# A change to a kernel

A Trainium2 kernel in Tile for eight cores. Each change is traced through the code before it is run; then its result is given, and at the end why.

## The inputs

From the reference program:

~~~python
kernel_name = 'mk_decoder_postln_d1_seqx_r4_e05b19'
~~~

The reference program's inputs, by name, type and shape, before any split over the cores:

~~~text
x: bfloat16 [16, 256, 256]
ctx_1024: bfloat16 [16, 256, 256]
L0_attn_w_attn: bfloat16 [256, 288]
L0_attn_w_proj: bfloat16 [256, 256]
L0_xattn_Wq: bfloat16 [256, 256]
L0_xattn_Wkv: bfloat16 [256, 512]
L0_xattn_Wproj: bfloat16 [256, 256]
L0_xattn_q_gamma: bfloat16 [16]
L0_xattn_k_gamma: bfloat16 [16]
L0_ffn_weights: bfloat16 [256, 256]
L0_ffn_scale: bfloat16 [256]
L0_ffn_bias: bfloat16 [256]
~~~

## The kernel

This version passes the check below.

~~~python
import concourse.bass as bass
from concourse import mybir
from concourse.libnrt import (
    PhysicalAddress,
    get_dma_mask_from_physical,
    logical_to_physical_core_id,
)
F32 = mybir.dt.float32
BF = mybir.dt.bfloat16
AF = mybir.ActivationFunctionType
OP = mybir.AluOpType
AX = mybir.AxisListType
P = 128
D = 256
H = 16
HD = 16
NB = 2
def input_shard_spec():
    return {
        "x": (("core_a", "core_b", "hbm"), None, None),
        "ctx_1024": (("core_a", "core_b", "hbm"), None, None),
    }
def kernel(tc, ins, outs):
    nc = tc.nc
    out = outs[0]
    nc.scalar.preload_act_table_set("natural_log_exp_and_others")
    with tc.sbuf_pool(name="const", bufs=1) as cp, tc.sbuf_pool(
        name="work", bufs=4
    ) as wp, tc.sbuf_pool(name="pp", bufs=8) as pp, tc.psum_pool(
        name="ps", bufs=2
    ) as ps, tc.psum_pool(name="po", bufs=2) as po, tc.psum_pool(name="pm", bufs=2) as pm:
        every = cp.tile([P, 8, 4, D], BF, name="every")
        nc.vector.memset(every[:], 0.0)
        with tc.collective(
            replica_groups=[list(range(8))], shared_outs=[every[:]], sems=4
        ) as cc:
            body(tc, nc, ins, out, cc, every, cp, wp, pp, ps, po, pm)
def body(tc, nc, ins, out, cc, every, cp, wp, pp, ps, po, pm):
    x_sb = cp.tile([P, 4, D], BF, name="x_sb")
    xv = ins["x"].rearrange("b (t p) d -> p (b t) d", p=P)
    w_qkv = cp.tile([P, 2, 288], BF, name="w_qkv")
    c_sb = cp.tile([P, 4, D], BF, name="c_sb")
    cv = ins["ctx_1024"].rearrange("b (t p) d -> p (b t) d", p=P)
    w_p1 = cp.tile([P, 2, D], BF, name="w_p1")
    w_q2 = cp.tile([P, 2, D], BF, name="w_q2")
    w_kv2 = cp.tile([P, 2, 2 * D], BF, name="w_kv2")
    w_p2 = cp.tile([P, 2, D], BF, name="w_p2")
    w_f = cp.tile([P, 2, D], BF, name="w_f")
    g2 = cp.tile([1, 2, HD], BF, name="g2")
    f_sc = cp.tile([1, D], BF, name="f_sc")
    f_b = cp.tile([1, D], BF, name="f_b")
    def wload(eng, t, nm):
        eng.dma_start(out=t[:], in_=ins[nm].rearrange("(c p) n -> p c n", p=P))
    def row(eng, dst, nm):
        eng.dma_start(out=dst, in_=ins[nm].rearrange("(o d) -> o d", o=1))
    nc.sync.dma_start(out=x_sb[:, 0:2, :], in_=xv[:, 0:2, :])
    wload(nc.scalar, w_qkv, "L0_attn_w_attn")
    nc.sync.dma_start(out=x_sb[:, 2:4, :], in_=xv[:, 2:4, :])
    nc.scalar.dma_start(out=c_sb[:], in_=cv[:])
    wload(nc.sync, w_kv2, "L0_xattn_Wkv")
    row(nc.sync, g2[:, 0, :], "L0_xattn_q_gamma")
    row(nc.scalar, g2[:, 1, :], "L0_xattn_k_gamma")
    wload(nc.sync, w_p1, "L0_attn_w_proj")
    wload(nc.sync, w_q2, "L0_xattn_Wq")
    wload(nc.sync, w_f, "L0_ffn_weights")
    wload(nc.sync, w_p2, "L0_xattn_Wproj")
    row(nc.sync, f_sc[:], "L0_ffn_scale")
    row(nc.sync, f_b[:], "L0_ffn_bias")
    ident = cp.tile([P, P], BF, name="ident")
    nc.gpsimd.memset(ident[:], 1.0)
    nc.gpsimd.affine_select(
        out=ident[:], in_=ident[:], pattern=[[-1, P]], compare_op=OP.is_equal,
        fill=0.0, base=0, channel_multiplier=1,
    )
    blk8 = cp.tile([P, 8], F32, name="blk8")
    nc.gpsimd.memset(blk8[:], 1.0)
    nc.gpsimd.affine_select(
        out=blk8[:], in_=blk8[:], pattern=[[-16, 8]], compare_op=OP.is_ge,
        fill=0.0, base=0, channel_multiplier=1,
    )
    nc.gpsimd.affine_select(
        out=blk8[:], in_=blk8[:], pattern=[[16, 8]], compare_op=OP.is_ge,
        fill=0.0, base=15, channel_multiplier=-1,
    )
    meo = cp.tile([P, 2], F32, name="meo")
    b8 = blk8[:].rearrange("p (j e) -> p e j", e=2)
    nc.vector.tensor_reduce(out=meo[:], in_=b8, axis=AX.X, op=OP.add)
    blkc = cp.tile([P, 2, H], BF, name="blkc")
    nc.vector.memset(blkc[:], 0.0)
    for c in range(2):
        nc.vector.tensor_scalar(
            out=blkc[:, c, 8 * c : 8 * c + 8], in0=blk8[:], scalar1=1.0 / HD,
            scalar2=None, op0=OP.mult,
        )
    ones = cp.tile([1, P], BF, name="ones")
    nc.vector.memset(ones[:], 1.0)
    one32 = cp.tile([1, 1], F32, name="one32")
    nc.vector.memset(one32[:], 1.0)
    mhalf = cp.tile([P, 1], F32, name="mhalf")
    nc.vector.memset(mhalf[:], -0.5)
    eps6 = cp.tile([P, 1], F32, name="eps6")
    nc.vector.memset(eps6[:], 1e-6)
    wk_rep = cp.tile([P, 2, P], BF, name="wk_rep")
    for c in range(2):
        nc.vector.tensor_copy(
            out=wk_rep[:, c, :].rearrange("p (j d) -> p j d", d=HD),
            in_=w_qkv[:, c, 256:272].unsqueeze(1).to_broadcast([P, 8, HD]),
        )
    def mm_tile():
        return pm.tile([P, 512], F32, name="mm", tag="mm")
    def mm_tile_bf():
        return pm.tile([P, 1024], BF, name="mmb", tag="mm")
    def transposed(srcs, dst, evac):
        tp = mm_tile_bf()
        n = len(srcs)
        v = tp[:, 0 : 2 * n * P].rearrange("p (c n) -> p c n", c=2)
        for t, src in enumerate(srcs):
            for c in range(2):
                nc.tensor.transpose(
                    v[:, c, t * P : (t + 1) * P], src[:, c * P : (c + 1) * P], ident[:]
                )
        evac(out=dst, in_=v)
    def proj_T(w, c0, srcT, n):
        qp = mm_tile()
        qv = qp[:, 0 : 2 * n].rearrange("p (c n) -> p c n", c=2)
        for c in range(2):
            for k in range(2):
                nc.tensor.matmul(
                    qv[:, c, :], lhsT=w[:, k, c0 + c * P : c0 + (c + 1) * P],
                    rhs=srcT[:, k, :], start=(k == 0), stop=(k == 1),
                )
        return qv
    qT1, ke1, ko1, v1 = {}, {}, {}, {}
    def self_proj(b):
        xT = cp.tile([P, 2, 256], BF, name=f"xT{b}")
        transposed([x_sb[:, 2 * b + i, :] for i in range(2)], xT[:], nc.vector.tensor_copy)
        kp = mm_tile()
        for k in range(2):
            nc.tensor.matmul(
                kp[:, 0:256], lhsT=wk_rep[:, k, :], rhs=xT[:, k, :],
                start=(k == 0), stop=(k == 1),
            )
        ke = cp.tile([P, 256], BF, name=f"ke1{b}")
        ko = cp.tile([P, 256], BF, name=f"ko1{b}")
        nc.vector.tensor_scalar(out=ke[:], in0=kp[:, 0:256], scalar1=meo[:, 0:1], scalar2=None, op0=OP.mult)
        nc.vector.tensor_scalar(out=ko[:], in0=kp[:, 0:256], scalar1=meo[:, 1:2], scalar2=None, op0=OP.mult)
        qv = proj_T(w_qkv, 0, xT, 256)
        q = cp.tile([P, 2, 256], BF, name=f"qT1{b}")
        nc.scalar.copy(out=q[:], in_=qv)
        vp = mm_tile()
        for tt in range(2):
            for k in range(2):
                nc.tensor.matmul(
                    vp[:, tt * 16 : tt * 16 + 16], lhsT=xT[:, k, tt * P : (tt + 1) * P],
                    rhs=w_qkv[:, k, 272:288], start=(k == 0), stop=(k == 1),
                )
        v = cp.tile([P, 2, 17], BF, name=f"v1{b}")
        nc.gpsimd.memset(v[:], 1.0)
        nc.vector.tensor_copy(
            out=v[:, :, 0:16], in_=vp[:, 0:32].rearrange("p (t d) -> p t d", t=2)
        )
        qT1[b], ke1[b], ko1[b], v1[b] = q, ke, ko, v
    def rms_rstd(srcT, nt, tag):
        sq = wp.tile([P, 2, nt * P], BF, name="sq", tag="sq" + tag)
        nc.gpsimd.tensor_tensor(out=sq[:], in0=srcT, in1=srcT, op=OP.mult)
        sp = mm_tile()
        for tt in range(nt):
            for c in range(2):
                nc.tensor.matmul(
                    sp[:, tt * 16 : tt * 16 + 16], lhsT=sq[:, c, tt * P : (tt + 1) * P],
                    rhs=blkc[:, c, :], start=(c == 0), stop=(c == 1),
                )
        lnv = wp.tile([P, nt * H], F32, name="lnv", tag="lnv" + tag)
        nc.scalar.activation(out=lnv[:], in_=sp[:, 0 : nt * H], func=AF.Ln, bias=eps6[:])
        rs = wp.tile([P, nt * H], BF, name="rs", tag="rs" + tag)
        nc.scalar.activation(out=rs[:], in_=lnv[:], func=AF.Exp, scale=-0.5)
        rx = wp.tile([P, nt, 2, P], BF, name="rx", tag="rx" + tag)
        nc.gpsimd.tensor_copy(
            out=rx[:].rearrange("p t c (h d) -> p (t c h) d", d=HD),
            in_=rs[:].unsqueeze(2).to_broadcast([P, nt * H, HD]),
        )
        rp = mm_tile()
        rv = rp[:, 0 : 2 * nt * P].rearrange("p (c n) -> p c n", c=2)
        for tt in range(nt):
            for c in range(2):
                nc.tensor.matmul(
                    rv[:, c, tt * P : (tt + 1) * P], lhsT=rx[:, tt, c, :], rhs=ident[:],
                    start=True, stop=True,
                )
        return rv
    gmeo = cp.tile([P, 2], F32, name="gmeo")
    def gamma_prep():
        grow = cp.tile([1, 8, HD], F32, name="grow")
        gpr = cp.tile([1, HD], F32, name="gpr")
        nc.vector.tensor_tensor(out=gpr[:], in0=g2[:, 0, :], in1=g2[:, 1, :], op=OP.mult)
        nc.vector.tensor_copy(out=grow[:], in_=gpr[:].unsqueeze(1).to_broadcast([1, 8, HD]))
        gp = mm_tile()
        nc.tensor.matmul(
            gp[:, 0:1], lhsT=grow[:].rearrange("o j d -> o (j d)"), rhs=one32[:],
            start=True, stop=True,
        )
        gcol = cp.tile([P, 1], F32, name="gcol")
        nc.vector.tensor_copy(out=gcol[:], in_=gp[:, 0:1])
        nc.vector.tensor_scalar(
            out=gmeo[:], in0=meo[:], scalar1=gcol[:], scalar2=None, op0=OP.mult
        )
    ke2, ko2, v2 = {}, {}, {}
    def ctx_side(b):
        cT = cp.tile([P, 2, 256], BF, name=f"cT{b}")
        transposed([c_sb[:, 2 * b + i, :] for i in range(2)], cT[:], nc.vector.tensor_copy)
        kv = proj_T(w_kv2, 0, cT, 256)
        ksb = wp.tile([P, 2, 256], BF, name="ksb", tag="ksb")
        nc.vector.tensor_copy(out=ksb[:], in_=kv)
        rv = rms_rstd(ksb[:], 2, "k")
        kh = wp.tile([P, 2, 256], BF, name="kh", tag="kh")
        nc.vector.tensor_tensor(out=kh[:], in0=ksb[:], in1=rv, op=OP.mult)
        ke = cp.tile([P, 2, 256], BF, name=f"ke2{b}")
        ko = cp.tile([P, 2, 256], BF, name=f"ko2{b}")
        nc.vector.tensor_scalar(out=ke[:], in0=kh[:], scalar1=gmeo[:, 0:1], scalar2=None, op0=OP.mult)
        nc.vector.tensor_scalar(out=ko[:], in0=kh[:], scalar1=gmeo[:, 1:2], scalar2=None, op0=OP.mult)
        v = cp.tile([P, 2, H, 17], BF, name=f"v2{b}")
        nc.gpsimd.memset(v[:], 1.0)
        vp = mm_tile()
        for tt in range(2):
            for k in range(2):
                nc.tensor.matmul(
                    vp[:, tt * 256 : tt * 256 + 256], lhsT=cT[:, k, tt * P : (tt + 1) * P],
                    rhs=w_kv2[:, k, 256:512], start=(k == 0), stop=(k == 1),
                )
        nc.vector.tensor_copy(
            out=v[:, :, :, 0:16], in_=vp[:].rearrange("p (t h d) -> p t h d", t=2, d=HD)
        )
        ke2[b], ko2[b], v2[b] = ke, ko, v
    wfT = cp.tile([P, 2, D], BF, name="wfT")
    def ffn_prep():
        sp = mm_tile()
        for c in range(2):
            nc.tensor.matmul(
                sp[:, c : c + 1], lhsT=f_sc[:, c * P : (c + 1) * P], rhs=ones[:, 0:1],
                start=True, stop=True,
            )
        fsc32 = cp.tile([P, 2], F32, name="fsc32")
        nc.vector.tensor_copy(out=fsc32[:], in_=sp[:, 0:2])
        ws = cp.tile([P, 2, D], BF, name="ws")
        nc.vector.tensor_scalar(
            out=ws[:], in0=w_f[:], scalar1=0.0, scalar2=2.0, op0=OP.is_ge, op1=OP.mult
        )
        ws2 = cp.tile([P, 2, D], BF, name="ws2")
        for c in range(2):
            nc.vector.tensor_scalar(
                out=ws2[:, c, :], in0=ws[:, c, :], scalar1=1.0, scalar2=fsc32[:, c : c + 1],
                op0=OP.subtract, op1=OP.mult,
            )
        transposed([ws2[:, 0, :], ws2[:, 1, :]], wfT[:], nc.vector.tensor_copy)
    def ln_apply(r, dst):
        st = wp.tile([P, 6], F32, name="st", tag="st")
        nc.vector.bn_stats(out=st[:], in_=r)
        mv = wp.tile([P, 2], F32, name="mv", tag="mv")
        nc.vector.bn_aggr(out=mv[:], in_=st[:])
        rstd = wp.tile([P, 1], F32, name="rstd", tag="rstd")
        ve = wp.tile([P, 1], F32, name="ve", tag="ve")
        nc.vector.tensor_scalar(
            out=ve[:], in0=mv[:, 1:2], scalar1=1e-5, scalar2=None, op0=OP.add
        )
        nc.gpsimd.tensor_tensor(out=rstd[:], in0=ve[:], in1=mhalf[:], op=OP.pow)
        nc.vector.tensor_scalar(
            out=dst, in0=r, scalar1=mv[:, 0:1], scalar2=rstd[:], op0=OP.subtract, op1=OP.mult
        )
    x1 = [cp.tile([P, D], BF, name=f"x1_{t}") for t in range(4)]
    x2 = [cp.tile([P, D], BF, name=f"x2_{t}") for t in range(4)]
    out_sb = cp.tile([P, 4, D], BF, name="out_sb")
    def finish(o, t, w_p, res, dst):
        ov = o[:, 0 : H * 17].rearrange("p (h e) -> p h e", e=17)
        linv = wp.tile([P, H], F32, name="linv", tag="linv")
        nc.vector.reciprocal(out=linv[:], in_=ov[:, :, 16])
        y = wp.tile([P, D], BF, name="y", tag="y")
        nc.vector.tensor_tensor(
            out=y[:].rearrange("p (h d) -> p h d", d=HD), in0=ov[:, :, 0:16],
            in1=linv[:].unsqueeze(2).to_broadcast([P, H, HD]), op=OP.mult,
        )
        yT = wp.tile([P, 2, P], BF, name="yT", tag="yT")
        transposed([y[:]], yT[:], nc.vector.tensor_copy)
        pr = mm_tile()
        nc.tensor.matmul(pr[:, 0:D], lhsT=ident[:], rhs=res, start=True, stop=False)
        for k in range(2):
            nc.tensor.matmul(
                pr[:, 0:D], lhsT=yT[:, k, :], rhs=w_p[:, k, :], start=False, stop=(k == 1)
            )
        ln_apply(pr[:, 0:D], dst)
    def attention(qt, kts, q, ke, ko, vx, causal):
        o = po.tile([P, 512], F32, name="o", tag="o")
        n = 0
        for kt in kts:
            for g in range(2):
                s = ps.tile([P, 2, 4, P], F32, name="s", tag="s")
                for c in range(2):
                    for e in range(2):
                        for jj in range(2):
                            rows = slice(64 * g + 32 * jj, 64 * g + 32 * jj + 32)
                            nc.tensor.matmul(
                                s[:, jj, 2 * c + e, :],
                                lhsT=(ke, ko)[e](c)[rows, kt * P : (kt + 1) * P],
                                rhs=q(c, rows), start=True, stop=True,
                                tile_position=(rows.start, 0),
                            )
                p = pp.tile([P, 2, 4, P], BF, name="p", tag="p")
                nc.scalar.activation(out=p[:], in_=s[:], func=AF.Exp, scale=0.25)
                if causal and kt == qt:
                    pv = p[:].rearrange("p j a n -> p (j a) n")
                    nc.gpsimd.affine_select(
                        out=pv, in_=pv, pattern=[[0, 8], [1, P]],
                        compare_op=OP.is_ge, fill=0.0, base=0, channel_multiplier=-1,
                    )
                for jj in range(2):
                    for c in range(2):
                        for e in range(2):
                            h = 8 * c + 2 * (2 * g + jj) + e
                            nc.tensor.matmul(
                                o[:, h * 17 : h * 17 + 17], lhsT=p[:, jj, 2 * c + e, :],
                                rhs=vx(kt, h), start=(n == 0),
                                stop=(kt == kts[-1] and n >= 16 * (len(kts) - 1)),
                                skip_group_check=True,
                            )
                            n += 1
        return o
    def self_att(b, qt):
        return attention(
            qt, [0] if qt == 0 else [1, 0],
            lambda c, rows: qT1[b][rows, c, qt * P : (qt + 1) * P],
            lambda c: ke1[b], lambda c: ko1[b], lambda kt, h: v1[b][:, kt, :], True,
        )
    qh = {}
    def x_prep(t):
        x1T = wp.tile([P, 2, P], BF, name="x1T", tag="x1T")
        transposed([x1[t][:]], x1T[:], nc.vector.tensor_copy)
        qv = proj_T(w_q2, 0, x1T, P)
        qsb = wp.tile([P, 2, P], BF, name="qsb", tag="qsb")
        nc.vector.tensor_copy(out=qsb[:], in_=qv)
        rv = rms_rstd(qsb[:], 1, "q")
        q = cp.tile([P, 2, P], BF, name=f"qh{t}")
        nc.vector.tensor_tensor(out=q[:], in0=qsb[:], in1=rv, op=OP.mult)
        qh[t] = q
    def cross_att(b, qt):
        t = 2 * b + qt
        return attention(
            qt, [0, 1], lambda c, rows: qh[t][rows, c, :],
            lambda c: ke2[b][:, c, :], lambda c: ko2[b][:, c, :],
            lambda kt, h: v2[b][:, kt, h, :], False,
        )
    def ffn(t):
        x2T = wp.tile([P, 2, P], BF, name="x2T", tag="x2T")
        transposed([x2[t][:]], x2T[:], nc.vector.tensor_copy)
        yp = mm_tile()
        nc.tensor.matmul(yp[:, 0:D], lhsT=ones[:], rhs=f_b[:], start=True, stop=False)
        for k in range(2):
            nc.tensor.matmul(
                yp[:, 0:D], lhsT=x2T[:, k, :], rhs=wfT[:, k, :], start=False, stop=(k == 1)
            )
        z = wp.tile([P, D], BF, name="z", tag="z")
        nc.vector.tensor_scalar(
            out=z[:], in0=yp[:, 0:D], scalar1=100.0, scalar2=-100.0, op0=OP.min, op1=OP.max
        )
        r = wp.tile([P, D], F32, name="r", tag="r")
        nc.vector.tensor_tensor(out=r[:], in0=z[:], in1=x2[t][:], op=OP.add)
        ln_apply(r[:], out_sb[:, t, :])
    ov = out.rearrange("(r b) (t p) d -> p r (b t) d", r=8, p=P)
    def send(t):
        for arm in tc.SwitchCoreId([mybir.EngineType.Pool], n=256):
            rank = arm.logical % 8
            node = arm.node_id_4
            phys0 = logical_to_physical_core_id(arm.logical - rank, node, trn_type="TRN2")
            pa = PhysicalAddress.from_phys(phys0, node_id=node)
            if rank == 0:
                cc.wait_entry_barrier(synchronizes=[every[:, :, t, :]])
                n = 0
                for r in range(1, 8):
                    ps_ = logical_to_physical_core_id(arm.logical + r, node, trn_type="TRN2")
                    n += bin(get_dma_mask_from_physical(ps_, phys0)).count("1")
                cc.wait_inc(cc.sems[t], n, acquire=[every[:, :, t, :]])
            else:
                mask = get_dma_mask_from_physical(int(arm) % 128, phys0)
                cc.remote_dma(
                    every[:, rank, t, :], out_sb[:, t, :], remote_sem=cc.sems[t],
                    pid=pa.pnc, routing_id=pa.rid, dma_engine_mask=mask,
                )
        nc.sync.dma_start(out=ov[:, 0, t, :], in_=out_sb[:, t, :])
        nc.sync.dma_start(out=ov[:, 1:8, t, :], in_=every[:, 1:8, t, :])
    def fin1(b, qt, o):
        t = 2 * b + qt
        finish(o, t, w_p1, x_sb[:, t, :], x1[t][:])
        x_prep(t)
    def fin2(b, qt, o):
        t = 2 * b + qt
        finish(o, t, w_p2, x1[t][:], x2[t][:])
        ffn(t)
    self_proj(0)
    o00 = self_att(0, 0)
    o01 = self_att(0, 1)
    fin1(0, 0, o00)
    self_proj(1)
    fin1(0, 1, o01)
    gamma_prep()
    ctx_side(0)
    o10 = self_att(1, 0)
    fin1(1, 0, o10)
    o11 = self_att(1, 1)
    fin1(1, 1, o11)
    ctx_side(1)
    ffn_prep()
    for t in range(4):
        b, qt = t // 2, t % 2
        o = cross_att(b, qt)
        fin2(b, qt, o)
        send(t)
~~~

## The check

Each version is built for the chip and then run in the instruction-level simulator with its race detector on. The run must end, and the outputs must be finite and agree with the reference within bounds. A version can fail by a data race, a semaphore race, a deadlock, NaN or inf, wrong values, a read of memory that it has not written, or a refusal by the build. The simulator fills memory that was never written with NaN and refuses most reads of bytes that still belong to an earlier tile. Tile gives a tile its slot at its first write; tiles of one tag take their slots in the order in which the code first writes them, while other ready work may be reordered; a deadlock over slots is found when the kernel is built.

## Change 1, to the kernel above

~~~diff
--- before.py
+++ after.py
@@ -28,13 +28,18 @@
         name="work", bufs=4
     ) as wp, tc.sbuf_pool(name="pp", bufs=8) as pp, tc.psum_pool(
         name="ps", bufs=2
-    ) as ps, tc.psum_pool(name="po", bufs=2) as po, tc.psum_pool(name="pm", bufs=2) as pm:
+    ) as ps, tc.psum_pool(name="po", bufs=1) as po, tc.psum_pool(name="pm", bufs=3) as pm:
         every = cp.tile([P, 8, 4, D], BF, name="every")
-        nc.vector.memset(every[:], 0.0)
         with tc.collective(
             replica_groups=[list(range(8))], shared_outs=[every[:]], sems=4
         ) as cc:
-            body(tc, nc, ins, out, cc, every, cp, wp, pp, ps, po, pm)
+            with tc.manual_schedule(
+                engines={
+                    mybir.EngineType.PE, mybir.EngineType.Activation,
+                    mybir.EngineType.DVE, mybir.EngineType.Pool,
+                }
+            ):
+                body(tc, nc, ins, out, cc, every, cp, wp, pp, ps, po, pm)
 def body(tc, nc, ins, out, cc, every, cp, wp, pp, ps, po, pm):
     x_sb = cp.tile([P, 4, D], BF, name="x_sb")
     xv = ins["x"].rearrange("b (t p) d -> p (b t) d", p=P)
@@ -82,9 +87,10 @@
         out=blk8[:], in_=blk8[:], pattern=[[16, 8]], compare_op=OP.is_ge,
         fill=0.0, base=15, channel_multiplier=-1,
     )
-    meo = cp.tile([P, 2], F32, name="meo")
-    b8 = blk8[:].rearrange("p (j e) -> p e j", e=2)
-    nc.vector.tensor_reduce(out=meo[:], in_=b8, axis=AX.X, op=OP.add)
+    mk4 = cp.tile([P, 4], F32, name="mk4")
+    nc.vector.tensor_reduce(
+        out=mk4[:], in_=blk8[:].rearrange("p (a j) -> p j a", a=2), axis=AX.X, op=OP.add
+    )
     blkc = cp.tile([P, 2, H], BF, name="blkc")
     nc.vector.memset(blkc[:], 0.0)
     for c in range(2):
@@ -92,6 +98,8 @@
             out=blkc[:, c, 8 * c : 8 * c + 8], in0=blk8[:], scalar1=1.0 / HD,
             scalar2=None, op0=OP.mult,
         )
+    mean_w = cp.tile([P, P], BF, name="mean_w")
+    nc.vector.memset(mean_w[:], 1.0 / D)
     ones = cp.tile([1, P], BF, name="ones")
     nc.vector.memset(ones[:], 1.0)
     one32 = cp.tile([1, 1], F32, name="one32")
@@ -100,12 +108,6 @@
     nc.vector.memset(mhalf[:], -0.5)
     eps6 = cp.tile([P, 1], F32, name="eps6")
     nc.vector.memset(eps6[:], 1e-6)
-    wk_rep = cp.tile([P, 2, P], BF, name="wk_rep")
-    for c in range(2):
-        nc.vector.tensor_copy(
-            out=wk_rep[:, c, :].rearrange("p (j d) -> p j d", d=HD),
-            in_=w_qkv[:, c, 256:272].unsqueeze(1).to_broadcast([P, 8, HD]),
-        )
     def mm_tile():
         return pm.tile([P, 512], F32, name="mm", tag="mm")
     def mm_tile_bf():
@@ -130,39 +132,59 @@
                     rhs=srcT[:, k, :], start=(k == 0), stop=(k == 1),
                 )
         return qv
-    qT1, ke1, ko1, v1 = {}, {}, {}, {}
+    qT1, k1, v1, xT = {}, {}, {}, {}
+    for b in range(NB):
+        v1[b] = cp.tile([P, 2, 17], BF, name=f"v1{b}")
+        nc.gpsimd.memset(v1[b][:], 1.0)
+    v2 = {}
+    for b in range(NB):
+        v2[b] = cp.tile([P, 2, H, 17], BF, name=f"v2{b}")
+        nc.gpsimd.memset(v2[b][:], 1.0)
+    wk_rep = cp.tile([P, 2, P], BF, name="wk_rep")
+    nc.scalar.copy(
+        out=wk_rep[:].rearrange("p c (j d) -> p c j d", d=HD),
+        in_=w_qkv[:, :, 256:272].unsqueeze(2).to_broadcast([P, 2, 8, HD]),
+    )
     def self_proj(b):
-        xT = cp.tile([P, 2, 256], BF, name=f"xT{b}")
-        transposed([x_sb[:, 2 * b + i, :] for i in range(2)], xT[:], nc.vector.tensor_copy)
+        x_ = cp.tile([P, 2, 256], BF, name=f"xT{b}")
+        xT[b] = x_
+        transposed([x_sb[:, 2 * b + i, :] for i in range(2)], x_[:], nc.vector.tensor_copy)
+        yield
         kp = mm_tile()
         for k in range(2):
             nc.tensor.matmul(
-                kp[:, 0:256], lhsT=wk_rep[:, k, :], rhs=xT[:, k, :],
-                start=(k == 0), stop=(k == 1),
-            )
-        ke = cp.tile([P, 256], BF, name=f"ke1{b}")
-        ko = cp.tile([P, 256], BF, name=f"ko1{b}")
-        nc.vector.tensor_scalar(out=ke[:], in0=kp[:, 0:256], scalar1=meo[:, 0:1], scalar2=None, op0=OP.mult)
-        nc.vector.tensor_scalar(out=ko[:], in0=kp[:, 0:256], scalar1=meo[:, 1:2], scalar2=None, op0=OP.mult)
-        qv = proj_T(w_qkv, 0, xT, 256)
+                kp[:, 0:256],
+                lhsT=wk_rep[:, k, :],
+                rhs=x_[:, k, :], start=(k == 0), stop=(k == 1),
+            )
+        kk = cp.tile([P, 4, 256], BF, name=f"k1{b}")
+        ksb = wp.tile([P, 256], BF, name="k1sb", tag="k1sb")
+        nc.vector.tensor_copy(out=ksb[:], in_=kp[:, 0:256])
+        for j in range(4):
+            nc.vector.tensor_scalar(
+                out=kk[:, j, :], in0=ksb[:], scalar1=mk4[:, j : j + 1], scalar2=None, op0=OP.mult
+            )
+        yield
+        qv = proj_T(w_qkv, 0, x_, 256)
         q = cp.tile([P, 2, 256], BF, name=f"qT1{b}")
         nc.scalar.copy(out=q[:], in_=qv)
+        yield
         vp = mm_tile()
         for tt in range(2):
             for k in range(2):
                 nc.tensor.matmul(
-                    vp[:, tt * 16 : tt * 16 + 16], lhsT=xT[:, k, tt * P : (tt + 1) * P],
+                    vp[:, tt * 16 : tt * 16 + 16], lhsT=x_[:, k, tt * P : (tt + 1) * P],
                     rhs=w_qkv[:, k, 272:288], start=(k == 0), stop=(k == 1),
                 )
-        v = cp.tile([P, 2, 17], BF, name=f"v1{b}")
-        nc.gpsimd.memset(v[:], 1.0)
         nc.vector.tensor_copy(
-            out=v[:, :, 0:16], in_=vp[:, 0:32].rearrange("p (t d) -> p t d", t=2)
-        )
-        qT1[b], ke1[b], ko1[b], v1[b] = q, ke, ko, v
-    def rms_rstd(srcT, nt, tag):
+            out=v1[b][:, :, 0:16], in_=vp[:, 0:32].rearrange("p (t d) -> p t d", t=2)
+        )
+        qT1[b], k1[b] = q, kk
+    def square(src, nt, tag):
         sq = wp.tile([P, 2, nt * P], BF, name="sq", tag="sq" + tag)
-        nc.gpsimd.tensor_tensor(out=sq[:], in0=srcT, in1=srcT, op=OP.mult)
+        nc.gpsimd.tensor_tensor(out=sq[:], in0=src, in1=src, op=OP.mult)
+        return sq
+    def rms_rs(sq, nt, bias, tag):
         sp = mm_tile()
         for tt in range(nt):
             for c in range(2):
@@ -171,14 +193,18 @@
                     rhs=blkc[:, c, :], start=(c == 0), stop=(c == 1),
                 )
         lnv = wp.tile([P, nt * H], F32, name="lnv", tag="lnv" + tag)
-        nc.scalar.activation(out=lnv[:], in_=sp[:, 0 : nt * H], func=AF.Ln, bias=eps6[:])
         rs = wp.tile([P, nt * H], BF, name="rs", tag="rs" + tag)
-        nc.scalar.activation(out=rs[:], in_=lnv[:], func=AF.Exp, scale=-0.5)
         rx = wp.tile([P, nt, 2, P], BF, name="rx", tag="rx" + tag)
-        nc.gpsimd.tensor_copy(
-            out=rx[:].rearrange("p t c (h d) -> p (t c h) d", d=HD),
-            in_=rs[:].unsqueeze(2).to_broadcast([P, nt * H, HD]),
-        )
+        def act():
+            nc.scalar.activation(out=lnv[:], in_=sp[:, 0 : nt * H], func=AF.Ln, bias=bias)
+            nc.scalar.activation(out=rs[:], in_=lnv[:], func=AF.Exp, scale=-0.5)
+            nc.gpsimd.tensor_copy(
+                out=rx[:].rearrange("p t c (h d) -> p (t c h) d", d=HD),
+                in_=rs[:].unsqueeze(2).to_broadcast([P, nt * H, HD]),
+            )
+        late.append(act)
+        return rx
+    def rms_spread(rx, nt):
         rp = mm_tile()
         rv = rp[:, 0 : 2 * nt * P].rearrange("p (c n) -> p c n", c=2)
         for tt in range(nt):
@@ -188,12 +214,13 @@
                     start=True, stop=True,
                 )
         return rv
-    gmeo = cp.tile([P, 2], F32, name="gmeo")
+    gmk = cp.tile([P, 4], F32, name="gmk")
     def gamma_prep():
         grow = cp.tile([1, 8, HD], F32, name="grow")
         gpr = cp.tile([1, HD], F32, name="gpr")
         nc.vector.tensor_tensor(out=gpr[:], in0=g2[:, 0, :], in1=g2[:, 1, :], op=OP.mult)
         nc.vector.tensor_copy(out=grow[:], in_=gpr[:].unsqueeze(1).to_broadcast([1, 8, HD]))
+        yield
         gp = mm_tile()
         nc.tensor.matmul(
             gp[:, 0:1], lhsT=grow[:].rearrange("o j d -> o (j d)"), rhs=one32[:],
@@ -202,24 +229,18 @@
         gcol = cp.tile([P, 1], F32, name="gcol")
         nc.vector.tensor_copy(out=gcol[:], in_=gp[:, 0:1])
         nc.vector.tensor_scalar(
-            out=gmeo[:], in0=meo[:], scalar1=gcol[:], scalar2=None, op0=OP.mult
-        )
-    ke2, ko2, v2 = {}, {}, {}
+            out=gmk[:], in0=mk4[:], scalar1=gcol[:], scalar2=None, op0=OP.mult
+        )
+    k2 = {}
     def ctx_side(b):
         cT = cp.tile([P, 2, 256], BF, name=f"cT{b}")
         transposed([c_sb[:, 2 * b + i, :] for i in range(2)], cT[:], nc.vector.tensor_copy)
+        yield
         kv = proj_T(w_kv2, 0, cT, 256)
         ksb = wp.tile([P, 2, 256], BF, name="ksb", tag="ksb")
         nc.vector.tensor_copy(out=ksb[:], in_=kv)
-        rv = rms_rstd(ksb[:], 2, "k")
-        kh = wp.tile([P, 2, 256], BF, name="kh", tag="kh")
-        nc.vector.tensor_tensor(out=kh[:], in0=ksb[:], in1=rv, op=OP.mult)
-        ke = cp.tile([P, 2, 256], BF, name=f"ke2{b}")
-        ko = cp.tile([P, 2, 256], BF, name=f"ko2{b}")
-        nc.vector.tensor_scalar(out=ke[:], in0=kh[:], scalar1=gmeo[:, 0:1], scalar2=None, op0=OP.mult)
-        nc.vector.tensor_scalar(out=ko[:], in0=kh[:], scalar1=gmeo[:, 1:2], scalar2=None, op0=OP.mult)
-        v = cp.tile([P, 2, H, 17], BF, name=f"v2{b}")
-        nc.gpsimd.memset(v[:], 1.0)
+        sq = square(ksb[:], 2, "k")
+        yield
         vp = mm_tile()
         for tt in range(2):
             for k in range(2):
@@ -228,10 +249,23 @@
                     rhs=w_kv2[:, k, 256:512], start=(k == 0), stop=(k == 1),
                 )
         nc.vector.tensor_copy(
-            out=v[:, :, :, 0:16], in_=vp[:].rearrange("p (t h d) -> p t h d", t=2, d=HD)
-        )
-        ke2[b], ko2[b], v2[b] = ke, ko, v
+            out=v2[b][:, :, :, 0:16], in_=vp[:].rearrange("p (t h d) -> p t h d", t=2, d=HD)
+        )
+        yield
+        rx = rms_rs(sq, 2, eps6[:], "k")
+        yield
+        yield
+        rv = rms_spread(rx, 2)
+        kh = wp.tile([P, 2, 256], BF, name="kh", tag="kh")
+        nc.vector.tensor_tensor(out=kh[:], in0=ksb[:], in1=rv, op=OP.mult)
+        kk = cp.tile([P, 4, 2, 256], BF, name=f"k2{b}")
+        k2[b] = kk
+        for j in range(4):
+            (nc.vector if j < 3 else nc.gpsimd).tensor_scalar(
+                out=kk[:, j, :, :], in0=kh[:], scalar1=gmk[:, j : j + 1], scalar2=None, op0=OP.mult
+            )
     wfT = cp.tile([P, 2, D], BF, name="wfT")
+    wqc = cp.tile([P, 2, D], BF, name="wqc")
     def ffn_prep():
         sp = mm_tile()
         for c in range(2):
@@ -251,8 +285,20 @@
                 out=ws2[:, c, :], in0=ws[:, c, :], scalar1=1.0, scalar2=fsc32[:, c : c + 1],
                 op0=OP.subtract, op1=OP.mult,
             )
+        yield
         transposed([ws2[:, 0, :], ws2[:, 1, :]], wfT[:], nc.vector.tensor_copy)
-    def ln_apply(r, dst):
+    def center_prep():
+        mp = mm_tile()
+        for k in range(2):
+            nc.tensor.matmul(
+                mp[:, 0:D], lhsT=mean_w[:], rhs=w_q2[:, k, :], start=(k == 0), stop=(k == 1)
+            )
+        for k in range(2):
+            nc.vector.tensor_tensor(
+                out=wqc[:, k, :], in0=w_q2[:, k, :], in1=mp[:, 0:D], op=OP.subtract
+            )
+        yield
+    def ln_stats(r):
         st = wp.tile([P, 6], F32, name="st", tag="st")
         nc.vector.bn_stats(out=st[:], in_=r)
         mv = wp.tile([P, 2], F32, name="mv", tag="mv")
@@ -263,13 +309,16 @@
             out=ve[:], in0=mv[:, 1:2], scalar1=1e-5, scalar2=None, op0=OP.add
         )
         nc.gpsimd.tensor_tensor(out=rstd[:], in0=ve[:], in1=mhalf[:], op=OP.pow)
+        return mv, ve, rstd
+    def ln_apply(r, mv, rstd, dst):
         nc.vector.tensor_scalar(
             out=dst, in0=r, scalar1=mv[:, 0:1], scalar2=rstd[:], op0=OP.subtract, op1=OP.mult
         )
     x1 = [cp.tile([P, D], BF, name=f"x1_{t}") for t in range(4)]
     x2 = [cp.tile([P, D], BF, name=f"x2_{t}") for t in range(4)]
     out_sb = cp.tile([P, 4, D], BF, name="out_sb")
-    def finish(o, t, w_p, res, dst):
+    qh = {}
+    def normalised(o):
         ov = o[:, 0 : H * 17].rearrange("p (h e) -> p h e", e=17)
         linv = wp.tile([P, H], F32, name="linv", tag="linv")
         nc.vector.reciprocal(out=linv[:], in_=ov[:, :, 16])
@@ -278,94 +327,56 @@
             out=y[:].rearrange("p (h d) -> p h d", d=HD), in0=ov[:, :, 0:16],
             in1=linv[:].unsqueeze(2).to_broadcast([P, H, HD]), op=OP.mult,
         )
-        yT = wp.tile([P, 2, P], BF, name="yT", tag="yT")
-        transposed([y[:]], yT[:], nc.vector.tensor_copy)
+        return y
+    def project(yT, w_p, res):
         pr = mm_tile()
         nc.tensor.matmul(pr[:, 0:D], lhsT=ident[:], rhs=res, start=True, stop=False)
         for k in range(2):
             nc.tensor.matmul(
                 pr[:, 0:D], lhsT=yT[:, k, :], rhs=w_p[:, k, :], start=False, stop=(k == 1)
             )
-        ln_apply(pr[:, 0:D], dst)
-    def attention(qt, kts, q, ke, ko, vx, causal):
-        o = po.tile([P, 512], F32, name="o", tag="o")
-        n = 0
-        for kt in kts:
-            for g in range(2):
-                s = ps.tile([P, 2, 4, P], F32, name="s", tag="s")
-                for c in range(2):
-                    for e in range(2):
-                        for jj in range(2):
-                            rows = slice(64 * g + 32 * jj, 64 * g + 32 * jj + 32)
-                            nc.tensor.matmul(
-                                s[:, jj, 2 * c + e, :],
-                                lhsT=(ke, ko)[e](c)[rows, kt * P : (kt + 1) * P],
-                                rhs=q(c, rows), start=True, stop=True,
-                                tile_position=(rows.start, 0),
-                            )
-                p = pp.tile([P, 2, 4, P], BF, name="p", tag="p")
-                nc.scalar.activation(out=p[:], in_=s[:], func=AF.Exp, scale=0.25)
-                if causal and kt == qt:
-                    pv = p[:].rearrange("p j a n -> p (j a) n")
-                    nc.gpsimd.affine_select(
-                        out=pv, in_=pv, pattern=[[0, 8], [1, P]],
-                        compare_op=OP.is_ge, fill=0.0, base=0, channel_multiplier=-1,
-                    )
-                for jj in range(2):
-                    for c in range(2):
-                        for e in range(2):
-                            h = 8 * c + 2 * (2 * g + jj) + e
-                            nc.tensor.matmul(
-                                o[:, h * 17 : h * 17 + 17], lhsT=p[:, jj, 2 * c + e, :],
-                                rhs=vx(kt, h), start=(n == 0),
-                                stop=(kt == kts[-1] and n >= 16 * (len(kts) - 1)),
-                                skip_group_check=True,
-                            )
-                            n += 1
-        return o
-    def self_att(b, qt):
-        return attention(
-            qt, [0] if qt == 0 else [1, 0],
-            lambda c, rows: qT1[b][rows, c, qt * P : (qt + 1) * P],
-            lambda c: ke1[b], lambda c: ko1[b], lambda kt, h: v1[b][:, kt, :], True,
-        )
-    qh = {}
-    def x_prep(t):
-        x1T = wp.tile([P, 2, P], BF, name="x1T", tag="x1T")
-        transposed([x1[t][:]], x1T[:], nc.vector.tensor_copy)
-        qv = proj_T(w_q2, 0, x1T, P)
+        return pr[:, 0:D]
+    def self_chain(t, o):
+        y = normalised(o)
+        yield
+        yT = wp.tile([P, 2, P], BF, name="yT", tag="yT")
+        transposed([y[:]], yT[:], nc.vector.tensor_copy)
+        yield
+        b, qt = t // 2, t % 2
+        rp = mm_tile()
+        rv = rp[:, 0:256].rearrange("p (c n) -> p c n", c=2)
+        for c in range(2):
+            nc.tensor.matmul(
+                rv[:, c, :], lhsT=ident[:], rhs=xT[b][:, c, qt * P : (qt + 1) * P],
+                start=True, stop=False,
+            )
+            for k in range(2):
+                nc.tensor.matmul(
+                    rv[:, c, :], lhsT=w_p1[:, k, c * P : (c + 1) * P], rhs=yT[:, k, :],
+                    start=False, stop=(k == 1),
+                )
+        rT = wp.tile([P, 2, P], BF, name="rT", tag="rT")
+        nc.vector.tensor_copy(out=rT[:], in_=rv)
+        yield
+        qv = proj_T(wqc, 0, rT, P)
+        r = project(yT, w_p1, x_sb[:, t, :])
         qsb = wp.tile([P, 2, P], BF, name="qsb", tag="qsb")
         nc.vector.tensor_copy(out=qsb[:], in_=qv)
-        rv = rms_rstd(qsb[:], 1, "q")
+        sq = square(qsb[:], 1, "q")
+        mv, ve, rstd = ln_stats(r)
+        eb = wp.tile([P, 1], F32, name="eb", tag="eb")
+        nc.vector.tensor_scalar(out=eb[:], in0=ve[:], scalar1=1e-6, scalar2=None, op0=OP.mult)
+        yield
+        rx = rms_rs(sq, 1, eb[:], "q")
+        ln_apply(r, mv, rstd, x1[t][:])
+        yield
+        rv2 = rms_spread(rx, 1)
         q = cp.tile([P, 2, P], BF, name=f"qh{t}")
-        nc.vector.tensor_tensor(out=q[:], in0=qsb[:], in1=rv, op=OP.mult)
+        nc.vector.tensor_tensor(out=q[:], in0=qsb[:], in1=rv2, op=OP.mult)
         qh[t] = q
-    def cross_att(b, qt):
-        t = 2 * b + qt
-        return attention(
-            qt, [0, 1], lambda c, rows: qh[t][rows, c, :],
-            lambda c: ke2[b][:, c, :], lambda c: ko2[b][:, c, :],
-            lambda kt, h: v2[b][:, kt, h, :], False,
-        )
-    def ffn(t):
-        x2T = wp.tile([P, 2, P], BF, name="x2T", tag="x2T")
-        transposed([x2[t][:]], x2T[:], nc.vector.tensor_copy)
-        yp = mm_tile()
-        nc.tensor.matmul(yp[:, 0:D], lhsT=ones[:], rhs=f_b[:], start=True, stop=False)
-        for k in range(2):
-            nc.tensor.matmul(
-                yp[:, 0:D], lhsT=x2T[:, k, :], rhs=wfT[:, k, :], start=False, stop=(k == 1)
-            )
-        z = wp.tile([P, D], BF, name="z", tag="z")
-        nc.vector.tensor_scalar(
-            out=z[:], in0=yp[:, 0:D], scalar1=100.0, scalar2=-100.0, op0=OP.min, op1=OP.max
-        )
-        r = wp.tile([P, D], F32, name="r", tag="r")
-        nc.vector.tensor_tensor(out=r[:], in0=z[:], in1=x2[t][:], op=OP.add)
-        ln_apply(r[:], out_sb[:, t, :])
     ov = out.rearrange("(r b) (t p) d -> p r (b t) d", r=8, p=P)
     def send(t):
-        for arm in tc.SwitchCoreId([mybir.EngineType.Pool], n=256):
+        for arm in tc.SwitchCoreId([mybir.EngineType.Pool, mybir.EngineType.SP], n=256):
             rank = arm.logical % 8
             node = arm.node_id_4
             phys0 = logical_to_physical_core_id(arm.logical - rank, node, trn_type="TRN2")
@@ -377,38 +388,142 @@
                     ps_ = logical_to_physical_core_id(arm.logical + r, node, trn_type="TRN2")
                     n += bin(get_dma_mask_from_physical(ps_, phys0)).count("1")
                 cc.wait_inc(cc.sems[t], n, acquire=[every[:, :, t, :]])
+                nc.sync.dma_start(out=ov[:, 0, t, :], in_=out_sb[:, t, :])
+                nc.sync.dma_start(out=ov[:, 1:8, t, :], in_=every[:, 1:8, t, :])
             else:
                 mask = get_dma_mask_from_physical(int(arm) % 128, phys0)
                 cc.remote_dma(
                     every[:, rank, t, :], out_sb[:, t, :], remote_sem=cc.sems[t],
                     pid=pa.pnc, routing_id=pa.rid, dma_engine_mask=mask,
                 )
-        nc.sync.dma_start(out=ov[:, 0, t, :], in_=out_sb[:, t, :])
-        nc.sync.dma_start(out=ov[:, 1:8, t, :], in_=every[:, 1:8, t, :])
-    def fin1(b, qt, o):
-        t = 2 * b + qt
-        finish(o, t, w_p1, x_sb[:, t, :], x1[t][:])
-        x_prep(t)
-    def fin2(b, qt, o):
-        t = 2 * b + qt
-        finish(o, t, w_p2, x1[t][:], x2[t][:])
-        ffn(t)
-    self_proj(0)
-    o00 = self_att(0, 0)
-    o01 = self_att(0, 1)
-    fin1(0, 0, o00)
-    self_proj(1)
-    fin1(0, 1, o01)
-    gamma_prep()
-    ctx_side(0)
-    o10 = self_att(1, 0)
-    fin1(1, 0, o10)
-    o11 = self_att(1, 1)
-    fin1(1, 1, o11)
-    ctx_side(1)
-    ffn_prep()
-    for t in range(4):
-        b, qt = t // 2, t % 2
-        o = cross_att(b, qt)
-        fin2(b, qt, o)
+    def cross_chain(t, o):
+        last = t == 3
+        y = normalised(o)
+        yield
+        yT = wp.tile([P, 2, P], BF, name="yT", tag="yT")
+        transposed([y[:]], yT[:], nc.vector.tensor_copy)
+        yield
+        r = project(yT, w_p2, x1[t][:])
+        mv, ve, rstd = ln_stats(r)
+        yield
+        ln_apply(r, mv, rstd, x2[t][:])
+        yield
+        x2T = wp.tile([P, 2, P], BF, name="x2T", tag="x2T")
+        transposed([x2[t][:]], x2T[:], nc.vector.tensor_copy)
+        yield
+        yp = mm_tile()
+        nc.tensor.matmul(yp[:, 0:D], lhsT=ones[:], rhs=f_b[:], start=True, stop=False)
+        for k in range(2):
+            nc.tensor.matmul(
+                yp[:, 0:D], lhsT=x2T[:, k, :], rhs=wfT[:, k, :], start=False, stop=(k == 1)
+            )
+        z = wp.tile([P, D], BF, name="z", tag="z")
+        nc.vector.tensor_scalar(
+            out=z[:], in0=yp[:, 0:D], scalar1=100.0, scalar2=-100.0, op0=OP.min, op1=OP.max
+        )
+        r2 = wp.tile([P, D], F32, name="r", tag="r")
+        (nc.vector if last else nc.gpsimd).tensor_tensor(out=r2[:], in0=z[:], in1=x2[t][:], op=OP.add)
+        yield
+        mv, ve, rstd = ln_stats(r2[:])
+        yield
+        ln_apply(r2[:], mv, rstd, out_sb[:, t, :])
         send(t)
+    class Unit:
+        def __init__(self, cross, t):
+            self.cross, self.t = cross, t
+            self.b, self.qt = t // 2, t % 2
+            self.kts = [0, 1] if cross else ([0] if self.qt == 0 else [1, 0])
+            self.o, self.n = None, 0
+    units = [Unit(False, t) for t in range(4)] + [Unit(True, t) for t in range(4)]
+    groups = [(u, kt, g) for u in units for kt in u.kts for g in range(2)]
+    s_of, p_of = {}, {}
+    def qk(i):
+        u, kt, g = groups[i]
+        s = ps.tile([P, 2, 4, P], F32, name="s", tag="s")
+        s_of[i] = s
+        for c in range(2):
+            for e in range(2):
+                j = 2 * g + e
+                for rg in range(2):
+                    rows = slice(64 * rg, 64 * rg + 64)
+                    if u.cross:
+                        lhsT = k2[u.b][rows, j, c, kt * P : (kt + 1) * P]
+                        rhs = qh[u.t][rows, c, :]
+                    else:
+                        lhsT = k1[u.b][rows, j, kt * P : (kt + 1) * P]
+                        rhs = qT1[u.b][rows, c, u.qt * P : (u.qt + 1) * P]
+                    nc.tensor.matmul(
+                        s[:, rg, 2 * c + e, :], lhsT=lhsT, rhs=rhs, start=True, stop=True,
+                        tile_position=(64 * rg, 0),
+                    )
+    def masked(i):
+        u, kt, g = groups[i]
+        return not u.cross and kt == u.qt
+    def softmax_exp(i):
+        p = pp.tile([P, 2, 4, P], BF, name="p", tag="p")
+        p_of[i] = p
+        nc.scalar.activation(out=p[:], in_=s_of.pop(i)[:], func=AF.Exp, scale=0.25)
+        if masked(i):
+            pv = p[:].rearrange("p j a n -> p (j a) n")
+            nc.gpsimd.affine_select(
+                out=pv, in_=pv, pattern=[[0, 8], [1, P]],
+                compare_op=OP.is_ge, fill=0.0, base=0, channel_multiplier=-1,
+            )
+    def pv(i):
+        u, kt, g = groups[i]
+        if u.o is None:
+            u.o = po.tile([P, 512], F32, name="o", tag="o")
+        total = 16 * len(u.kts)
+        p = p_of.pop(i)
+        for rg in range(2):
+            for c in range(2):
+                for e in range(2):
+                    h = 8 * c + 4 * rg + 2 * g + e
+                    nc.tensor.matmul(
+                        u.o[:, h * 17 : h * 17 + 17], lhsT=p[:, rg, 2 * c + e, :],
+                        rhs=v2[u.b][:, kt, h, :] if u.cross else v1[u.b][:, kt, :],
+                        start=(u.n == 0), stop=(u.n >= total - 16), skip_group_check=True,
+                    )
+                    u.n += 1
+        return u if u.n == total else None
+    late = []
+    active = []
+    starts = {
+        0: [lambda: self_proj(1), center_prep],
+        2: [gamma_prep],
+        3: [lambda: ctx_side(0)],
+        9: [lambda: ctx_side(1)],
+        14: [ffn_prep],
+    }
+    def step():
+        for gen in list(active):
+            try:
+                next(gen)
+            except StopIteration:
+                active.remove(gen)
+    for _ in self_proj(0):
+        pass
+    qk(0)
+    qk(1)
+    pending = []
+    i = 0
+    while i < len(groups) or pending or active:
+        for make in starts.get(i, []):
+            active.append(make())
+        step()
+        done = []
+        while pending and pending[0][1] <= i:
+            u = pv(pending.pop(0)[0])
+            if u is not None:
+                done.append(u)
+        if i < len(groups):
+            softmax_exp(i)
+            pending.append((i, i + (2 if masked(i) else 1)))
+        for f in late:
+            f()
+        late.clear()
+        if i + 2 < len(groups):
+            qk(i + 2)
+        for u in done:
+            active.append((cross_chain if u.cross else self_chain)(u.t, u.o))
+        i += 1
~~~

### Trace

1. The diff, in order.
- Pools: `po` goes 2→1, `pm` 2→3. The memset of `every` goes. `tc.manual_schedule` holds PE, ACT, DVE and Pool to program order.
- `meo` becomes `mk4` [P,4]; `mean_w` is new; `wk_rep` is written on ACT; the `v1`, `v2` memsets move up front.
- `self_proj`, `ctx_side`, `gamma_prep`, `ffn_prep` become generators; `k1`, `k2` carry four masked copies.
- `rms_rstd` splits into `square`, `rms_rs` (with `late`) and `rms_spread`.
- `center_prep` and `wqc` are new; `self_chain` projects from `rT` with `eb` as bias.
- `send` switches Pool and SP, with the output DMAs inside rank 0's arm.
- Attention becomes `qk`, `softmax_exp`, `pv` under a pipeline loop.

2. PSUM space. An `s` tile is 2·4·128·4 = 4096 bytes, two banks; two slots take 4. `o` takes 1 bank, `mm` 3 (512 fp32, or 1024 bf16, is 2 KiB). The total is 8 of 8 banks, so it fits.

3. Do two row tiles write one bank? `s[:, rg, 2*c+e, :]` spans 4·128·4 = 2 KiB per `rg`, so `rg`=0 fills the first bank and `rg`=1 the second. `tile_position=(64*rg, 0)` therefore ties each row tile to its own bank, and the Trainium skill's PSUM page names only different row tiles in the same bank as the hazard. Operands start at partition 0 or 64, matching the position.

4. Head indices. `blk8` viewed as "p (a j) -> p j a" and summed over a gives `mk4[p,j]`=1 where p's head modulo 4 is j. Within rows 64·rg..64·rg+63 sit heads 4rg..4rg+3 of chunk c, so copy j leaves head 8c+4rg+j. With j=2g+e this is `h = 8 * c + 4 * rg + 2 * g + e`. For c=1, rg=1, g=1, e=1 it gives 15. The 16 heads of each `kt` are covered once.

5. Units and groups: u0 has 0,1; u1 2–5; u2 6,7; u3 8–11; cross units 12–15, 16–19, 20–23, 24–27. Masked groups 0–3 and 6–9 are due two trips later, the rest one. The `pv` calls by trip: 2:{0}, 3:{1}, 4:{2}, 5:{3,4}, 6:{5}, 8:{6}, 9:{7}, 10:{8}, 11:{9,10}, 12:{11}, 13:{12}, and the last, 28:{27}.

6. Can one `po` slot deadlock? That needs the next unit's first `pv` issued before the previous unit's `normalised`. u0 finishes in trip 3; its chain reads `o` in trip 4's `step()`, before `pv(2)`. u1 finishes in 6, is read in 7, and u2 starts in 8. u3 finishes in 12, is read in 13's step, before `pv(12)`. u4 finishes in 16, is read in 17 before `pv(16)`. The double pops in trips 5 and 11 stay inside u1 and u3. Each slot wait points backwards in program order.

7. Are the dictionaries filled before `qk`? `self_proj(1)` steps at 0–3, so `qT1[1]`, `k1[1]` exist when `qk(6)` runs in trip 4. Chain 0 steps at 4–9, so `qh[0]` precedes `qk(12)` in trip 10. `qh[1]` arrives at 12 for `qk(16)` in 14, `qh[2]` at 15 for `qk(20)` in 18, `qh[3]` at 18 for `qk(24)` in 22. `ctx_side(0)` steps 3–8 and `ctx_side(1)` 9–14: `k2` is ready for 10 and 18. `gmk` is written in trip 3, before 8; `wqc` in trip 0, before 7; `wfT` in 15, before the first FFN in 22.

8. Can `mm` with three slots deadlock? The tiles held past their step are `r`, until `ln_apply` next trip, and `sp`, until `late`.
- Trip 8: r0 is live; ctx takes and frees one; chain 0 takes `sp`, then releases r0; chain 1 takes `tp`.
- Trip 11: r1 and `sp`; r1 released; `vp`, then chain 2's `tp`, while `sp` waits.
- Trip 14, the worst: r2, ctx spread, `sp`, r2 released, chain 3's `tp`, `ffn_prep`'s `sp`. After chain 2's `sp` only two tiles are first written before `late` runs.
Even under strict rotation the third tile after any held one comes after that one's last reader. `qk(i+2)` likewise follows `softmax_exp(i)`, satisfying two `s` slots.

9. `late` order: the closure puts Ln, Exp and the Pool spread after that trip's `softmax_exp`; `rms_spread` is in a later trip (8→9 for chain 0, 6→8 for ctx 0). `rx` is thus written before the matmul reads it. The tags "k" and "q" each run at most once per trip.

10. Arithmetic. `mean_w`ᵀ·Wq holds the column means in every row, so r·`wqc` = (r−mean r)·Wq. With normalisation scale ve^-0.5, q's RMS factor becomes 1/sqrt(m + 1e-6·ve), matching `eb`. Gamma stays on the k side. `rT` is built transposed from `xT` plus `w_p1`ᵀ`yT`; its chunk c=1 opens with start only after chunk c=0 is complete, so the cleared written-bits spoil no open sum.

11. `o` bits: one start at `u.n`=0 clears the bank, and each later head slice overwrites first, then adds. No other start reaches that bank during the unit.

12. Legality. Pool operands are `ksb`/`qsb`, `rs`, `kh`, `gmk`, `z`, `x2`, `ve`: all SBUF. DVE instructions with two tensor inputs have at most one in PSUM (`w_q2` against `mp`, `kh` against `rv`). The `wk_rep` copy is [P,2,8,16] on both sides.

13. Who writes `every` now? Its removed memset served cores that read it after the switch. The reads sit only in rank 0's arm, slots 1:8, after `cc.wait_inc(cc.sems[t], n, acquire=...)`, and each sender writes slot `rank`. Slot 0 is never read. Other ranks no longer write `out`; before, they stored zeros for other ranks' parts, so their `out` could not have been the full result.

14. Is the SP DMA ordered behind the wait? SP is now in the switch, and `acquire=[every[:, :, t, :]]` covers the DMA's range; `out_sb[:, t, :]` is ordered by its DVE write. How the builder treats a two-engine switch under the manual schedule is not printed. Senders wait on nothing from rank 0's later work, so Pool stalling on rank 0 ends.

15. Weighing: slots, indices, bits and algebra all close. The riskiest new access is SP's read of `every` without the memset, closed by the `acquire` on `cc.wait_inc` in the same arm. The forecast is a pass, with residual doubt over the switch and the unwritten shared tile.

Verdict before the run: it passes the check (chance of passing: 77 in 100).

### Result

The version passed the check.

## Why change 1 passed

A near version read memory that it had not written, or went out of bounds:

~~~text
concourse.bass_interp.WorkerFailure: Worker process crashed during simulation: 3 (exit code 1), 6 (exit code 1)
Worker 3 raised RuntimeError: Attempt to read data for sbuf tensor every_113 (id: 6) accessed memory that's uninitialized
(The other workers' errors are in this exception's `raised`, and on stderr.)
~~~

From that version to this one:

~~~diff
--- before.py
+++ after.py
@@ -377,5 +377,5 @@
     ov = out.rearrange("(r b) (t p) d -> p r (b t) d", r=8, p=P)
     def send(t):
-        for arm in tc.SwitchCoreId([mybir.EngineType.Pool], n=256):
+        for arm in tc.SwitchCoreId([mybir.EngineType.Pool, mybir.EngineType.SP], n=256):
             rank = arm.logical % 8
             node = arm.node_id_4
@@ -389,4 +389,6 @@
                     n += bin(get_dma_mask_from_physical(ps_, phys0)).count("1")
                 cc.wait_inc(cc.sems[t], n, acquire=[every[:, :, t, :]])
+                nc.sync.dma_start(out=ov[:, 0, t, :], in_=out_sb[:, t, :])
+                nc.sync.dma_start(out=ov[:, 1:8, t, :], in_=every[:, 1:8, t, :])
             else:
                 mask = get_dma_mask_from_physical(int(arm) % 128, phys0)
@@ -395,6 +397,4 @@
                     pid=pa.pnc, routing_id=pa.rid, dma_engine_mask=mask,
                 )
-        nc.sync.dma_start(out=ov[:, 0, t, :], in_=out_sb[:, t, :])
-        nc.sync.dma_start(out=ov[:, 1:8, t, :], in_=every[:, 1:8, t, :])
     def cross_chain(t, o):
         last = t == 3
~~~

The easiest place to break was the removed `nc.vector.memset(every[:], 0.0)`. Remote writes go only to rank 0's core: `cc.remote_dma(every[:, rank, t, :], ...)` targets `phys0`. On ranks 1 to 7 nothing else writes `every`.

In the near version `nc.sync.dma_start(out=ov[:, 1:8, t, :], in_=every[:, 1:8, t, :])` stood after the switch, so every core ran it. Worker 3 then read `every_113` uninitialized, as the message says; worker 6 crashed too, but its error is not printed. That worker 3 is a non-zero rank is likely; the message gives worker numbers, not ranks. A wait after the join could not help ranks 1 to 7, since no write to their copies exists.

The passing version puts that read inside `if rank == 0:` and adds `mybir.EngineType.SP` to the switch, so the arm can hold SP's DMAs. On rank 0 the read covers slots 1 to 7, exactly those that seven senders fill. `cc.wait_inc(cc.sems[t], n, acquire=[every[:, :, t, :]])` holds that read until the count arrives; slot 0 is left unwritten and unread, because `ov[:, 0, t, :]` takes `out_sb`.

The kernel before the change kept the read after the switch safely because the memset had filled every copy. The deciding rule, that never-written memory may as a rule not be read, comes from the stated check and the message.

On a chip. No chip run of this version is shown, and a pass in the simulator leaves that open.

The trace in hindsight. The forecast was right. Step 13 decided it: the reads sit only in rank 0's arm, slots 1 to 7 have remote writers, and slot 0 is not read. Its aside on the old kernel is loose: a non-zero rank stored its own `out_sb` in part 0 and zeros in parts 1 to 7, its own part included. The trip, slot and bank counts of steps 2 and 5 to 9 recount correctly.

Step 12 is incomplete: "Pool operands are `ksb`/`qsb`, `rs`, `kh`, `gmk`, `z`, `x2`, `ve`" leaves out, among others, `mhalf` and the `p` tiles of `affine_select`, both in SBUF. Its pair "`kh` against `rv`" is misnamed: the inputs are `ksb` and `rv`, and `kh` is the output; the limit of one PSUM input still holds.

Step 14 is false in "so Pool stalling on rank 0 ends": by default `cc.wait_inc` itself holds no engine; later accesses to the buffers in `acquire=` wait.

Step 14 left the two-engine switch open as unprinted; the pass settles that it builds and runs in the simulator. Step 15's doubt about the unwritten shared tile is settled there too.

To carry over. When the initial fill of a collective's receive buffer is removed, check on every rank who writes each slot that is read, and that a rank receiving nothing does not run the read after the switch joins.
